# A change to a kernel

A Trainium2 kernel in raw Bass for eight cores. Each change is traced through the code before it is run; then its result is given, and at the end why.

## The inputs

The reference program's inputs, by name, type and shape, before any split over the cores:

~~~text
x: float32 [32, 100, 512]
ctx_4096: float32 [32, 1444, 512]
L0_attn_attn_qkvw: float32 [512, 1536]
L0_attn_attn_qkvb: float32 [1536]
L0_attn_attn_ow: float32 [512, 512]
L0_attn_attn_ob: float32 [512]
L0_xattn_wq: float32 [512, 512]
L0_xattn_wk: float32 [128, 512]
L0_xattn_wv: float32 [128, 512]
L0_xattn_wo: float32 [512, 512]
L0_xattn_ln_w: float32 [512]
L0_ffn_gate_wq: int32 [1792, 512]
L0_ffn_gate_scale: float32 [1792]
L0_ffn_up_wq: int32 [1792, 512]
L0_ffn_up_scale: float32 [1792]
L0_ffn_down_wq: int32 [512, 1792]
L0_ffn_down_scale: float32 [512]
~~~

## The kernel

This version passes the check below. Parts that the changes do not touch are left out, as marked.

~~~python
from contextlib import ExitStack
import concourse.bass as bass
from concourse import mybir
F32 = mybir.dt.float32
F32R = mybir.dt.float32r
I32 = mybir.dt.int32
ALU = mybir.AluOpType
ACT = mybir.ActivationFunctionType
AX = mybir.AxisListType
CORES, ALL_BATCHES = 8, 32
BATCH, SEQ, HID = ALL_BATCHES // CORES, 100, 512
TOK = BATCH * SEQ
CTX = 1444
HEADS, HD = 32, 16
KV = 8
REP = HEADS // KV
FFN = 1792
EARLY = 12
P = 128
CH = HID // P
EPS = 1e-5
SCALE = 0.25
VW = HD + 1
UN = [484, 480, 480]
UNITS = len(UN)
U0 = [sum(UN[:u]) for u in range(UNITS)]
UT = 4
KTN = [UN[k // UT] // UT for k in range(UNITS * UT)]
KT = len(KTN)
K0 = [sum(KTN[:k]) for k in range(KT)]
KTW, UW = max(KTN), max(UN)
TERMS = 3
STACK = TERMS * HD
PAIRS = 2
HALVES = KV // (2 * PAIRS)
GROUPS = 2 * PAIRS
PARTS = BATCH * HALVES
COLS = 2 * REP * SEQ
FULL, REST = divmod(COLS, P)
PER_PAIR = FULL * UNITS + 1
MAXIMA = PAIRS * PER_PAIR
UR = CTX // UNITS + 1
R0 = [0, UR, CTX - UR]
REST_COLS = (2 * UNITS - 1) * REST
MROW_DMAS = 2 * (PAIRS + 1)
KST_DMAS = 2 * TERMS
QST_DMAS = 2 * TERMS + TERMS
def triple(nc, out, lhs, rhs):
    last = None
    for n, ((ah, al), (bh, bl)) in enumerate(zip(lhs, rhs)):
        nc.tensor.matmul(out, ah, bh, start=n == 0, stop=False)
        nc.tensor.matmul(out, ah, bl, start=False, stop=False)
        last = nc.tensor.matmul(out, al, bh, start=False, stop=n == len(lhs) - 1)
    return last
def load_key_stacks(queue, keys, kparts, part, loaded):
    for group in range(2):
        for r, kind in enumerate((0, 0, 1)):
            at = STACK * group + HD * r
            src = kparts[kind].rearrange("(h a g d) k -> h g d a k", h=HALVES, a=PAIRS, g=2)
            queue.dma_start(keys[at:at + HD].bitcast(F32), src[part, group]).then_inc(loaded, 16)
def load_query_stacks(queue, queries, rest_queries, qparts, b, loaded):
    for group in range(2):
        for r, kind in enumerate((0, 1, 0)):
# ... lines 64 to 76 left out
def maximum(n):
    h, rest = divmod(n, MAXIMA)
    pair, rest = divmod(rest, PER_PAIR)
# ... lines 80 to 86 left out
        at = (UNITS - 1 - unit) * REST
# ... lines 88 to 95 left out
class Ring:
# ... lines 97 to 99 left out
    def bank(self, name):
        return self.uses[name] % self.banks
    def before(self, name):
# ... lines 103 to 108 left out
def encode_schedule():
    steps = [("inputs", 0), ("weights", 0, 0), ("inputs", 1), ("weights", 0, 1), ("weights", 1)]
    taken = 0
    reduced = 0
    queried = 0
    unread = []
    def maxima(count):
        nonlocal reduced
        end = min(reduced + count, MAXIMA)
        steps.extend([("max", n) for n in range(reduced, end)])
        if reduced < end == MAXIMA:
            steps.append(("turn_maxima", 0))
        reduced = end
    def read():
# ... lines 123 to 143 left out
    def early_queries():
# ... lines 145 to 167 left out
    for b in range(BATCH):
# ... lines 169 to 188 left out
        if b > 0:
            steps += [("normed_turned", b - 1)]
# ... lines 191 to 197 stand in the diff
    chunks(1)
    maxima(TAIL[1])
    steps += [("project", b)]
# ... lines 201 to 204 left out
    maxima(TAIL[3])
    steps += [("rms", b)]
    chunks(CHUNKS)
# ... lines 208 to 221 stand in the diff
    QUAD = (0, 2, 1, 3)
    CX = SPLIT_AHEAD + 1
    CF = 5
    with ExitStack() as ctx:
        def sb(name, shape, dt):
# ... lines 227 to 234 stand in the diff
        lnw_b = sb("lnw_b", [SEQ, HID], F32)
        ident = sb("ident", [P, P], F32)
# ... lines 237 to 252 stand in the diff
        otok = sb("otok", [SEQ, HID], F32)
        hn = otok
        oT_h = sb("oT_h", [P, CH, SEQ], F32R)
        oT_l = sb("oT_l", [P, CH, SEQ], F32R)
        q0_h, q0_l = oT_h, oT_l
        pmax = sb("pmax", [P, PAIRS, FULL, UNITS], F32)
# ... lines 259 to 268 stand in the diff
        rstd = sb("rstd", [SEQ, 1], F32)
        x1 = sb("x1", [SEQ, 2, HID], F32)
# ... lines 271 to 280 left out
        ps_x = ctx.enter_context(nc.psum_tensor("e_ps_x", [P, 2, 512], F32))
# ... lines 282 to 313 left out
        x_read = [sem(f"x_read{i}") for i in range(2)]
# ... lines 315 to 322 left out
        ssq_done = sem("ssq_done")
        me_done = sem("me_done")
# ... lines 325 to 332 stand in the diff
        qst0_ready = sem("qst0_ready")
        kst0_in = sem("kst0_in")
        qst0_in = sem("qst0_in")
        nmax_done = sem("nmax_done")
        mhi_done = sem("mhi_done")
# ... lines 338 to 344 stand in the diff
        CTX_HALF = 4
        def half_of(piece, h):
# ... lines 347 to 359 left out
        def wait_full(engine, step):
            engine.wait_ge(x_full[ring.bank(step)], ring.count(step))
        def wait_read(engine, step):
            engine.wait_ge(x_read[ring.bank(step)], ring.count(step))
# ... lines 364 to 367 left out
        def _(sp):
# ... lines 369 to 400 left out
            for step, *at in schedule:
# ... lines 402 to 425 left out
                elif step == "early_queries" and at[0] == CH - 1:
                    for m in range(CH):
                        wait_read(sp, ("early_queries", m))
                    for part, q in enumerate((q0_h, q0_l)):
                        sp.dma_start(qparts[part, 0].rearrange("c p t -> p c t"), q[:, :, :].bitcast(F32)).then_inc(q0_sent, 16)
                elif step == "load_queries":
                    sp.wait_ge(q0_sent, 2 * 16)
                    sp.wait_ge(qst0_ready, 2)
                    load_query_stacks(nc.sync, qst0, qrest0, qparts, 0, qst0_in)
                elif step == "turn_maxima":
# ... lines 436 to 452 stand in the diff
                i = ring.bank(step)
                if ring.before(step) > 0:
                    pe.wait_ge(x_read[i], ring.before(step))
# ... lines 456 to 460 left out
            def features(step, slot, tokens=slice(0, TOK)):
                out, full = use(step)
                some_features(out[:, tokens], step[1], slot, tokens).then_inc(full, 1)
# ... lines 464 to 471 left out
            def scores(b, n):
# ... lines 473 to 485 left out
            def turn(step):
# ... lines 487 to 502 left out
            def tokens(step):
# ... lines 504 to 537 left out
            for s in schedule:
# ... lines 539 to 557 left out
                elif step == "tokens_turned":
                    wait_read(pe, ("tokens", at[0], 1))
                    turn_rows(s, otok)
                elif step == "project":
                    wait_read(pe, ("tokens_turned", at[0]))
                    hidden(s, [(oT_h[:, c, :], oT_l[:, c, :]) for c in range(CH)], 1)
# ... lines 564 to 573 stand in the diff
                elif step == "max":
                    if at[0] == 0:
                        pe.wait_ge(kst0_in, 16 * KST_DMAS)
                        pe.wait_ge(qst0_in, 16 * QST_DMAS)
                    _, pair, tile, unit = maximum(at[0])
                    out, full = use(s)
                    scores_to_reduce(nc, out, qst0[:, pair, :], qrest0[:, pair, :], kst0[:, pair, :], tile, unit).then_inc(full, 1)
# ... lines 581 to 593 left out
        def _(act):
# ... lines 595 to 602 left out
            def turn(step):
# ... lines 604 to 608 left out
            for s in schedule:
# ... lines 610 to 658 left out
                elif step == "tokens_turned":
                    wait_full(act, s)
                    if at[0] > 0:
                        wait_full(act, ("project", at[0] - 1))
                    if at[0] == 2:
                        act.wait_ge(q0_sent, 2 * 16)
                    nc.scalar.copy(oT_h[:, :, :], tokens4(ps_x[:, ring.bank(s), :])).then_inc(oT_high, 1)
                elif step == "norm":
                    act.wait_ge(x1_done, at[0] + 1)
                    if at[0] > 0:
                        wait_full(act, ("normed_turned", at[0] - 1))
                    nc.scalar.activation(hn[:, :], x1[:, at[0] % 2, :], ACT.Square, scale=HID ** -0.5,
                                         accum_out=ssq[:, :]).then_inc(ssq_done, 1)
# ... lines 672 to 680 stand in the diff
                    nc.scalar.mul(q0_h[:, at[0], :], ps_x[:, ring.bank(s), 0:SEQ], SCALE).then_inc(q0_high, 1)
        @block.vector
        def _(dve):
            def weights(piece, *half):
                slot = piece % 2
                for h in half or range(2):
                    n = half_of(piece, h)
                    dve.wait_ge(w_high, n + 1)
                    nc.vector.tensor_tensor(w_l[:, slot, 2 * h:2 * h + 2, :], stage[:, n % 2, :].rearrange("p (c n) -> p c n", c=2),
                                            w_h[:, slot, 2 * h:2 * h + 2, :].bitcast(F32), ALU.subtract).then_inc(w_split, 1)
# ... lines 691 to 703 left out
            def turn(step):
# ... lines 705 to 709 left out
            def tokens(step):
# ... lines 711 to 721 left out
            for s in schedule:
# ... lines 723 to 777 left out
                elif step == "norm":
                    b = at[0]
                    dve.wait_ge(rstd_done, b + 1)
                    nc.vector.tensor_scalar(x1[:, b % 2, :], x1[:, b % 2, :], mv[:, 0:1], rstd[:, :], ALU.subtract, ALU.mult).then_inc(x1_done, 1)
                elif step == "rms":
                    b = at[0]
                    dve.wait_ge(rrms_done, b + 1)
                    if b > 0:
                        wait_full(dve, ("normed_turned", b - 1))
                    nc.vector.scalar_tensor_tensor(hn[:, :], x1[:, b % 2, :], rrms[:, :], lnw_b[:, :], ALU.mult, ALU.mult).then_inc(hn_done, 1)
                elif step == "normed_turned":
# ... lines 789 to 800 stand in the diff
                    nc.vector.scalar_tensor_tensor(q0_l[:, m, :], ps_x[:, ring.bank(s), 0:SEQ], SCALE, q0_h[:, m, :].bitcast(F32),
                                                   ALU.mult, ALU.subtract).then_inc(x_read[ring.bank(s)], 1)
                elif step == "max":
                    n = at[0]
                    _, pair, tile, unit = maximum(n)
                    scores = ps_x[:, ring.bank(s), :]
                    wait_full(dve, s)
                    if tile < FULL:
                        nc.vector.reduce_max(pmax[:, pair, tile, unit:unit + 1], scores[:, 0:UN[unit]], AX.X).then_inc(x_read[ring.bank(s)], 1)
# ... lines 810 to 829 left out
        def _(pool):
# ... lines 831 to 837 left out
            for step, *at in schedule:
# ... lines 839 to 853 left out
                elif step == "ctx_read":
# ... lines 855 to 859 left out
                    nc.gpsimd.tensor_tensor(kp_l[:, u % 2, 0:w], kp_l[:, u % 2, 0:w], kp_h[:, u % 2, 0:w].bitcast(F32),
                                            ALU.subtract).then_inc(kp_low, 1)
                elif step == "early_keys":
                    pool.wait_ge(w_split, 2 * len(pieces) + 1)
                    nc.gpsimd.memset(kst0[:, :, :].bitcast(F32), 1.0).then_inc(kst0_ready, 1)
                    pool.wait_ge(in_split, 2)
                    wait_read(pool, ("queries", CH - 1))
# ... lines 867 to 872 stand in the diff
                    pool.wait_ge(xb_in[b % 2], 16 * (b // 2 + 1))
                    nc.gpsimd.tensor_tensor(xb[:, b % 2, :], xb[:, b % 2, :], bout_b[:, :], ALU.add).then_inc(xb_done, 1)
                elif step == "project":
# ... lines 876 to 880 left out
                elif step == "norm":
                    b = at[0]
                    pool.wait_ge(ssq_done, b + 1)
# ... lines 884 to 890 stand in the diff
        def sem(name):
            return ctx.enter_context(nc.semaphore("c_" + name))
        HH = GROUPS * REP
# ... lines 894 to 900 stand in the diff
                                                          (("gate", gate_in), ("up", up_in), ("down", down_in))]
        STAGES = 3
        LOW_AT, FLAG_AT = 7 * KT + 4, 7 * KT + 9
        def square_at(i):
            return 8 + (i - CH) * 19 // 10
        def to_keep(i):
            kind, at, _ = PIECES[i]
            return kind == "wo" or kind != "down" and at < EARLY
        def kept(i):
# ... lines 910 to 916 stand in the diff
        pmax = sb("pmax", [P, 2, PAIRS, FULL, UNITS], F32)
        prest = sb("prest", [UNITS * REST, 2, PAIRS], F32)
        nmax = sb("nmax", [P, PAIRS * FULL], F32)
        nrest = sb("nrest", [PAIRS, REST], F32)
        mrow_h = sb("mrow_h", [PAIRS * FULL, P], F32R)
        mrow_l = sb("mrow_l", [PAIRS * FULL, P], F32R)
        mrest_h = sb("mrest_h", [PAIRS, REST], F32R)
        mrest_l = sb("mrest_l", [PAIRS, REST], F32R)
# ... lines 925 to 931 left out
        x1 = sb("x1", [SEQ, HID], F32)
# ... lines 933 to 938 left out
        stage = sb("stage", [P, STAGES, HID], I32)
        squares = sb("squares", [P, HID], F32)
        size = sb("size", [P, TILES * 3], F32)
        size_col = sb("size_col", [P, 1], F32)
# ... lines 943 to 948 stand in the diff
        ps_pv = ctx.enter_context(nc.psum_tensor("c_ps_pv", [P, 512], F32))
# ... lines 950 to 957 stand in the diff
        nmax_done = sem("nmax_done")
# ... lines 959 to 963 left out
        mrow_in = sem("mrow_in")
# ... lines 965 to 973 left out
        x1_in_sb = sem("x1_in")
# ... lines 975 to 988 left out
        size_most_done = sem("size_most_done")
# ... lines 990 to 996 stand in the diff
        def maxima_of(s):
            return next((h for h in range(1, PARTS) if taken_by(s - 2) < MAXIMA * (h + 1) <= taken_by(s - 1)), None)
        def step_work(s):
            h, k = divmod(s, KT)
            now = [("max", n) for n in taken(s)]
            parts = [now[0:1], now[1:2], now[2:3], now[3:]]
            if maxima_of(s):
                parts[1] = parts[1] + [("turn", maxima_of(s))]
            if k == 1 and h > 0:
                parts[2] = [("out", h - 1)] + parts[2]
            if h % HALVES == 0 and h > 0 and k in AFTER:
                parts[2] = [(AFTER[k], h // HALVES - 1)] + parts[2]
            if s in (LOW_AT, FLAG_AT):
                parts[2] = parts[2] + [("low" if s == LOW_AT else "flag", 0)]
            return parts
# ... lines 1012 to 1018 stand in the diff
        def load_piece(queue, i):
            kind, at, src = PIECES[i]
            if kind == "wo":
                queue.dma_start(stage[:, i % STAGES, :].bitcast(F32), wo[:, at, :]).then_inc(piece_in[i % STAGES], 16)
            else:
                queue.dma_start(stage[:, i % STAGES, :], src[at]).then_inc(piece_in[i % STAGES], 16)
        block = ctx.enter_context(nc.Block())
        @block.sync
        def _(sp):
            def load_keys(h):
                b, part = divmod(h, HALVES)
                if h >= SLOTS:
                    for i in range(PAIRS):
# ... lines 1032 to 1037 stand in the diff
                    for i in range(PAIRS):
                        sp.wait_ge(st_full[i], KT * HALVES * (b - QB + 1))
                load_query_stacks(nc.sync, qst[b % QB], qrest[b % QB], qparts, b, qst_in[b % QB])
            def load_maxima(h):
                b, part = divmod(h, HALVES)
                sp.wait_ge(mx_read, place["turn", h] + 1)
                sp.wait_ge(mrest_done, h)
                load_maxima_rows(nc.sync, qst[b % QB], part, (mrow_h, mrest_h), (mrow_l, mrest_l), mrow_in)
            def load_x1(b):
                if b > 0:
                    sp.wait_ge(mx_read, place["proj", b - 1] + 1)
                sp.dma_start(x1[:, :], x1_in[b]).then_inc(x1_in_sb, 16)
            def load_pieces(pieces):
                for i in pieces:
# ... lines 1052 to 1060 stand in the diff
            for h in range(PARTS):
                if h > 0 and h + SLOTS - 1 < PARTS:
                    load_keys(h + SLOTS - 1)
# ... lines 1064 to 1076 left out
        def _(pe):
            def to_bank(use):
                i = place[use]
                if i >= MX:
                    pe.wait_ge(mx_read, i - MX + 1)
                return i % MX
            def take_maximum(n):
                h, pair, tile, unit = maximum(n)
                b, part = divmod(h, HALVES)
                if n % MAXIMA == 0:
                    if b > 0:
                        pe.wait_ge(qst_in[b % QB], 16 * QST_DMAS * loads(b, QB))
                    pe.wait_ge(kst_in[h % SLOTS], 16 * KST_DMAS * loads(h, SLOTS))
                bank = to_bank(("max", n))
                if n % MAXIMA == 0 and h < SLOTS:
                    pe.wait_ge(k_ones[h], 1)
                rows = slice(0, P if b < QB else 2 * STACK)
# ... lines 1094 to 1099 stand in the diff
                nc.tensor.transpose(ps_mx[0:PAIRS * FULL, bank, 0:P], nmax[:, :], ident[:, :])
                nc.tensor.transpose(ps_mx[0:PAIRS, bank, P:P + UNITS * REST], prest[:, h % 2, :],
# ... lines 1102 to 1109 stand in the diff
                    done = nc.tensor.matmul(ps_st[0:KTN[k], pair, group, 0:REP * SEQ], kst[h % SLOTS][:, pair, K0[k]:K0[k] + KTN[k]],
                                            qst[h // HALVES % QB][:, h % HALVES * PAIRS + pair, group * REP * SEQ:(group + 1) * REP * SEQ],
                                            start=True, stop=True)
                done.then_inc(st_full[pair], 1)
            def values(s):
                h, k = divmod(s, KT)
                b, part = divmod(h, HALVES)
# ... lines 1117 to 1124 left out
            def turn_outputs(h):
# ... lines 1126 to 1135 left out
            def turn_tokens(b):
                pe.wait_ge(mx_read, place["out", HALVES * b + HALVES - 1] + 1)
                turn_rows(("o_turned", b), otok[:, :, :].rearrange("p a n -> p (a n)"), oT_full)
            def project(b):
                pe.wait_ge(mx_read, place["o_turned", b] + 1)
# ... lines 1141 to 1145 left out
            def turn_normed(b):
                pe.wait_ge(x2_done, b + 1)
# ... lines 1148 to 1157 stand in the diff
                    scores(s, 0)
                for kind, at in parts[0] + parts[1]:
                    fill[kind](at)
# ... lines 1161 to 1200 left out
        def _(dve):
            def take_maximum(n):
                h, pair, tile, unit = maximum(n)
# ... lines 1204 to 1207 left out
                if tile < FULL:
                    out, scores = pmax[:, h % 2, pair, tile, unit:unit + 1], ps_mx[:, bank, 0:UN[unit]]
                else:
                    out, scores = prest[:, h % 2, pair:pair + 1], ps_mx[0:UNITS * REST, bank, 0:UR]
                nc.vector.reduce_max(out, scores, AX.X).then_inc(mx_read, 1)
                if n % MAXIMA == MAXIMA - 1:
                    dve.wait_ge(mx_read, place["max", n] + 1)
                    if h > 1:
# ... lines 1216 to 1221 stand in the diff
                rest = ps_mx[0:PAIRS, bank, P:P + UNITS * REST].rearrange("p (u c) -> p c u", u=UNITS)
                dve.wait_ge(m_full, h)
                if h > 1:
                    dve.wait_ge(mrow_in, 16 * MROW_DMAS * (h - 1))
                nc.vector.tensor_copy(mrow_h[:, :], turned).then_inc(mhi_done, 1)
# ... lines 1227 to 1229 left out
                nc.vector.tensor_tensor(mrow_l[:, :], turned, mrow_h[:, :].bitcast(F32), ALU.subtract).then_inc(mx_read, 1)
# ... lines 1231 to 1233 left out
            def outputs(h):
# ... lines 1235 to 1240 left out
                b, part = divmod(h, HALVES)
# ... lines 1242 to 1246 left out
            def split_turned(step, full, high_done, high, low):
# ... lines 1248 to 1252 left out
                nc.vector.tensor_tensor(low, turned, high.bitcast(F32), ALU.subtract).then_inc(mx_read, 1)
            def split_tokens(b):
                if b > 0:
                    dve.wait_ge(proj_full, b)
# ... lines 1257 to 1262 stand in the diff
                dve.wait_ge(x1_in_sb, 16 * (b + 1))
                nc.vector.tensor_tensor(x2[:, b, :], ps_mx[0:SEQ, place["proj", b] % MX, :], x1[:, :], ALU.add).then_inc(mx_read, 1)
                dve.wait_ge(mx_read, place["proj", b] + 1)
                nc.vector.bn_stats(stats[:, :], x2[:, b, :]).then_inc(stats_done, 1)
# ... lines 1267 to 1270 left out
            def norm(b):
                dve.wait_ge(rstd_done, b + 1)
                nc.vector.tensor_scalar(x2[:, b, :], x2[:, b, :], mv[:, 0:1], rstd[:, :], ALU.subtract, ALU.mult).then_inc(x2_done, 1)
# ... lines 1274 to 1276 left out
            def low_parts_flag(_):
                dve.wait_ge(size_in, 16)
# ... lines 1279 to 1287 stand in the diff
        def _(pool):
            identity(nc, pool, ident[:, :], zeroed).then_inc(const_done, 1)
# ... lines 1290 to 1292 left out
            for slot in range(2, SLOTS):
                nc.gpsimd.memset(kst[slot][2 * STACK:P].bitcast(F32), 1.0).then_inc(k_ones[slot], 1)
                pool.wait_ge(k_ones[slot], 1)
            for b in range(1, QB):
                nc.gpsimd.memset(qrest[b][:, :, :].bitcast(F32), 0.0).then_inc(q_zeroed[b], 1)
                nc.gpsimd.memset(qst[b][:, :, :].bitcast(F32), 0.0).then_inc(q_zeroed[b], 1)
            def keep(i):
# ... lines 1300 to 1305 stand in the diff
                piece = stage[:, i % STAGES, :].bitcast(F32)
                nc.gpsimd.tensor_copy(wo_h[:, at, :], piece).then_inc(wo_high, 1)
                pool.wait_ge(wo_high, at + 1)
                nc.gpsimd.tensor_tensor(wo_l[:, at, :], piece, wo_h[:, at, :].bitcast(F32), ALU.subtract).then_inc(piece_kept, 1)
# ... lines 1310 to 1321 left out
                if to_keep(i):
                    keep(i)
# ... lines 1324 to 1330 stand in the diff
        def sem(name):
            return ctx.enter_context(nc.semaphore("f_" + name))
        TILES = FFN // P
        PIECES = 3
        STAGES = 4
        WEIGHTS = []
        for tile in range(TILES):
            WEIGHTS.append(("down", tile))
            late = EARLY + tile // 2
            if late < TILES:
# ... lines 1341 to 1347 stand in the diff
        gs = sb("gs", [P, TILES], F32)
        us = sb("us", [P, TILES], F32)
        ds = sb("ds", [SEQ, HID], F32)
# ... lines 1351 to 1390 left out
                return late_h[:, ("gate", "up").index(kind), tile - EARLY, :]
            return (gate_h if kind == "gate" else up_h)[:, tile, :]
# ... lines 1393 to 1396 left out
            return range(ready["down", tile] - 1, ready.get(("down", tile + 1), len(WEIGHTS) + 1) - 1)
# ... lines 1398 to 1431 left out
        def _(pe):
            def tiles(low):
# ... lines 1434 to 1438 left out
                def features(out, tile, piece):
                    w_high, w_low = weights(tile, piece)
                    for c in range(CH):
                        cols = slice(c * P, (c + 1) * P)
                        nc.tensor.matmul(out, w_high[:, cols], x2T_h[:, c, :], start=c == 0, stop=False)
                        done = nc.tensor.matmul(out, w_high[:, cols], x2T_l[:, c, :], start=False, stop=not low and c == CH - 1)
                        if low:
                            done = nc.tensor.matmul(out, w_low[:, cols], x2T_h[:, c, :], start=False, stop=c == CH - 1)
                    return done
# ... lines 1448 to 1452 left out
                def outputs(tile):
                    w_high, w_low = weights(tile, 2)
                    pe.wait_ge(hid_split, tile + 1)
                    for b in range(BATCH):
                        tokens = slice(b * SEQ, (b + 1) * SEQ)
                        first, last = tile == 0, tile == TILES - 1
# ... lines 1459 to 1549 left out
def program(nc, x, xT, ctxT, wqkv, bqk, bv, wout, bout, wqT, lnw, wkvT, head_mask, wo, gate, gscale, up, uscale, down, dscale, y):
    def scratch(name, shape, dt):
        return nc.dram_tensor(name, shape, dt, kind="Internal").ap()
    x1 = scratch("x1_scratch", (BATCH, SEQ, HID), F32)
    qparts = scratch("qparts_scratch", (2, BATCH, CH, P, SEQ), F32)
    kparts = scratch("kparts_scratch", (BATCH, 2, P, CTX), F32)
    low = scratch("low_scratch", (P, 1), F32)
    with ExitStack() as ctx:
        def sb(name, shape, dt):
            return ctx.enter_context(nc.sbuf_tensor(name, shape, dt))
        vaug = sb("vaug", [KTW, BATCH, KT, KV, VW], F32)
        with ExitStack() as before:
# ... lines 1562 to 1567 stand in the diff
            xT_f = early("e_xT_f", [P, CH, TOK])
            bv_b = early("e_bv_b", [SEQ, HID])
            bqk_b = early("e_bqk_b", [P, 2 * CH])
            mask = early("e_mask", [P, 2])
# ... lines 1572 to 1586 stand in the diff
    from concourse.bass_utils import run_bass_kernel_spmd
    a = {name: np.asarray(value) for name, value in inputs.items()}
# ... lines 1589 to 1591 left out
    x, ctx = a["x"], a["ctx_4096"]
# ... lines 1593 to 1608 left out
        "gate": a["L0_ffn_gate_wq"].reshape(tiles, P, CH, P).transpose(0, 3, 2, 1).reshape(tiles, P, HID),
        "gscale": a["L0_ffn_gate_scale"].reshape(tiles, P).T,
        "up": a["L0_ffn_up_wq"].reshape(tiles, P, CH, P).transpose(0, 3, 2, 1).reshape(tiles, P, HID),
        "uscale": a["L0_ffn_up_scale"].reshape(tiles, P).T,
        "down": a["L0_ffn_down_wq"].T.reshape(tiles, P, HID),
# ... lines 1614 to 1617 left out
    for name, value in {**per_core, **shared}.items():
        for core in range(CORES):
            maps[core][name] = np.ascontiguousarray(value[core] if name in per_core else value)
        args.append(nc.dram_tensor(name, maps[0][name].shape, mybir.dt.from_np(value.dtype), kind="ExternalInput").ap())
    args.append(nc.dram_tensor("y", (BATCH, SEQ, HID), F32, kind="ExternalOutput").ap())
# ... lines 1623 to 1625 left out
~~~

## The check

Each version is built for the chip and then run in the instruction-level simulator with its race detector on. The run must end, and the outputs must be finite and agree with the reference within bounds. A version can fail by a data race, a semaphore race, a deadlock, NaN or inf, wrong values, a read of memory that it has not written, or a refusal by the build. The simulator fills memory that was never written with NaN and refuses most reads of bytes that still belong to an earlier tile.

## Change 1, to the kernel above

~~~diff
--- before.py
+++ after.py
@@ -191,7 +191,7 @@
         if b == 1:
             steps.append(("early_keys",))
     b = BATCH - 1
-    steps += [("tokens", b, 0), ("tokens", b, 1)]
+    steps += [("tokens", b, 0), ("tokens", b, 1), ("second_keys",)]
     chunks(1)
     maxima(TAIL[0])
     steps += [("tokens_turned", b)]
@@ -208,14 +208,13 @@
     read()
     maxima(TAIL[4])
     steps += [("ctx_turned", BATCH * UNITS - 1), ("normed_turned", b)]
-    for m in range(CH):
-        steps.append(("query_parts", m))
-        maxima(-(-(MAXIMA - reduced) // (CH - m)))
+    assert reduced == MAXIMA
     return steps
-def encode(nc, x, xT, ctxT, wqkv, bqk, bv, wout, bout, wqT, lnw, wkvT, head_mask, stage, xT_f, bv_b, bqk_b, mask, vaug, kst0, qst0, qrest0, x1_out, qparts, kparts):
+def encode(nc, x, xT, ctxT, wqkv, bqk, bv, wout, bout, wqT, lnw, wkvT, head_mask, stage, xT_f, bv_b, bqk_b, mask, prob, xT_h, xT_l, w_h, w_l, xb,
+           vaug, kst0, kst1, qst0, qrest0, mrow_h, mrow_l, mrest_h, mrest_l, kst1_in, kst1_ones, mrow_in, x1_out, qparts, kparts):
     schedule = encode_schedule()
     ring = Ring([s for s in schedule if s[0] in ("keys", "queries", "values", "turn", "tokens", "tokens_turned", "project",
-                                                "normed_turned", "query_parts", "ctx_turned", "early_queries", "max", "turn_maxima")], 2)
+                                                "normed_turned", "ctx_turned", "early_queries", "max", "turn_maxima")], 2)
     CTX_UNITS = BATCH * UNITS
     HALF_HEADS = HEADS // 2
     QUADS = HALF_HEADS // 4
@@ -227,8 +226,6 @@
             return ctx.enter_context(nc.sbuf_tensor("e_" + name, shape, dt))
         def sem(name):
             return ctx.enter_context(nc.semaphore("e_" + name))
-        w_h = sb("w_h", [P, 2, CH, HID], F32R)
-        w_l = sb("w_l", [P, 2, CH, HID], F32R)
         wkv_h = sb("wkv_h", [P, CH, 2 * P], F32R)
         wkv_l = sb("wkv_l", [P, CH, 2 * P], F32R)
         bout_b = sb("bout_b", [SEQ, HID], F32)
@@ -237,16 +234,10 @@
         zeros = sb("zeros", [1, P], F32)
         half = sb("half", [SEQ, 1], F32)
         eps = sb("eps", [SEQ, 1], F32)
-        xT_h = sb("xT_h", [P, CH, TOK], F32R)
-        xT_l = sb("xT_l", [P, CH, TOK], F32R)
-        xb = sb("xb", [SEQ, 2, HID], F32)
         qT = sb("qT", [P, CH, TOK], F32)
         kdiag = sb("kdiag", [P, CH, 2, TOK], F32)
-        q_h = kdiag[:, :, 0, :].bitcast(F32R)
-        q_l = qT
         vself = sb("vself", [SEQ, BATCH, HEADS, VW], F32)
         smax = sb("smax", [SEQ, 2, HALF_HEADS], F32)
-        prob = sb("prob", [SEQ, 2, HALF_HEADS, SEQ], F32)
         pT = sb("pT", [SEQ, 2, 4, SEQ], F32)
         oT = sb("oT", [P, 2, 4 * SEQ], F32)
         rsum = sb("rsum", [SEQ, HEADS], F32)
@@ -259,10 +250,6 @@
         prest = sb("prest", [UNITS * REST, PAIRS], F32)
         nmax = sb("nmax", [P, PAIRS * FULL], F32)
         nrest = sb("nrest", [PAIRS, REST], F32)
-        mrows = prob[0:PAIRS * FULL, 0, :, :].rearrange("p h k -> p (h k)").bitcast(F32R)
-        mrow_h, mrow_l = mrows[:, 0:P], mrows[:, P:2 * P]
-        mrest_h = sb("mrest_h", [PAIRS, REST], F32R)
-        mrest_l = sb("mrest_l", [PAIRS, REST], F32R)
         stats = sb("stats", [SEQ, 6], F32)
         mv = sb("mv", [SEQ, 2], F32)
         ve = sb("ve", [SEQ, 1], F32)
@@ -325,8 +312,6 @@
         rrms_done = sem("rrms_done")
         hn_done = sem("hn_done")
         hT_high = sem("hT_high")
-        q_high = sem("q_high")
-        q_sent = sem("q_sent")
         q0_high = sem("q0_high")
         q0_sent = sem("q0_sent")
         kst0_ready = sem("kst0_ready")
@@ -338,7 +323,6 @@
         nrest_done = sem("nrest_done")
         mrest_high = sem("mrest_high")
         mrest_done = sem("mrest_done")
-        mrow_in = sem("mrow_in")
         pieces = [wqkv[:, :, HID:2 * HID], wqkv[:, :, 0:HID], wqkv[:, :, 2 * HID:3 * HID], wout, wqT]
         before = [None, None, ("keys", CH - 1), ("queries", CH - 1), ("values", BATCH - 1)]
         first_use = {("keys", 0): 0, ("queries", 0): 1, ("values", 0): 2, ("project", 0): 3, ("early_queries", 0): 4}
@@ -436,17 +420,12 @@
                     wait_read(sp, ("turn_maxima", 0))
                     sp.wait_ge(mrest_done, 1)
                     load_maxima_rows(nc.sync, qst0, 0, (mrow_h, mrest_h), (mrow_l, mrest_l), mrow_in)
-                elif step == "query_parts":
-                    m = at[0]
-                    wait_read(sp, ("query_parts", m))
-                    for part, q in enumerate((q_h[:, m].bitcast(F32), q_l[:, m, :])):
-                        sp.dma_start(qparts[part, 1:, m].rearrange("b p t -> p b t"), q[:, SEQ:TOK].rearrange("p (b t) -> p b t", t=SEQ)
-                                     ).then_inc(q_sent, 16)
+                elif step == "second_keys":
+                    wait_full(sp, ("turn", BATCH - 1, 1, QUADS - 1))
+                    load_key_stacks(nc.sync, kst1, kparts[0], 1, kst1_in)
             for i in range(2):
                 sp.wait_ge(x1_sent[i], 16 * (BATCH // 2))
                 sp.wait_ge(kp_sent[i], 2 * 16 * (CTX_UNITS // 2))
-            sp.wait_ge(q_sent, 2 * 16 * CH)
-            sp.wait_ge(mrow_in, 16 * MROW_DMAS)
         @block.tensor
         def _(pe):
             def use(step):
@@ -564,10 +543,6 @@
                 elif step == "normed_turned":
                     pe.wait_ge(hn_done, at[0] + 1)
                     turn_rows(s, hn)
-                elif step == "query_parts":
-                    for b in range(1, BATCH):
-                        wait_read(pe, ("normed_turned", b))
-                    features(s, 0, slice(SEQ, TOK))
                 elif step == "early_queries":
                     wait_read(pe, ("normed_turned", 0))
                     features(s, 0, batch(0))
@@ -672,9 +647,6 @@
                 elif step == "normed_turned":
                     wait_full(act, s)
                     nc.scalar.copy(xT_h[:, :, batch(at[0])], tokens4(ps_x[:, ring.bank(s), :])).then_inc(hT_high, 1)
-                elif step == "query_parts":
-                    wait_full(act, s)
-                    nc.scalar.mul(q_h[:, at[0], SEQ:TOK], ps_x[:, ring.bank(s), SEQ:TOK], SCALE).then_inc(q_high, 1)
                 elif step == "early_queries":
                     wait_full(act, ("project", 1))
                     wait_full(act, s)
@@ -789,12 +761,6 @@
                     dve.wait_ge(hT_high, at[0] + 1)
                     nc.vector.tensor_tensor(xT_l[:, :, batch(at[0])], tokens4(ps_x[:, ring.bank(s), :]),
                                             xT_h[:, :, batch(at[0])].bitcast(F32), ALU.subtract).then_inc(x_read[ring.bank(s)], 1)
-                elif step == "query_parts":
-                    m = at[0]
-                    dve.wait_ge(q_high, m + 1)
-                    nc.vector.scalar_tensor_tensor(q_l[:, m, SEQ:TOK], ps_x[:, ring.bank(s), SEQ:TOK], SCALE,
-                                                   q_h[:, m, SEQ:TOK].bitcast(F32), ALU.mult, ALU.subtract
-                                                   ).then_inc(x_read[ring.bank(s)], 1)
                 elif step == "early_queries":
                     m = at[0]
                     dve.wait_ge(q0_high, m + 1)
@@ -867,6 +833,9 @@
                     wait_read(pool, ("values", BATCH - 1))
                     nc.gpsimd.memset(qst0[:, :, :].bitcast(F32), 0.0).then_inc(qst0_ready, 1)
                     nc.gpsimd.memset(qrest0[:, :, :].bitcast(F32), 0.0).then_inc(qst0_ready, 1)
+                elif step == "second_keys":
+                    wait_full(pool, ("turn", BATCH - 1, 1, QUADS - 1))
+                    nc.gpsimd.memset(kst1[2 * STACK:P].bitcast(F32), 1.0).then_inc(kst1_ones, 1)
                 elif step == "scores" and at[1] == 1:
                     b = at[0]
                     pool.wait_ge(const_in, 3 * 16)
@@ -884,7 +853,7 @@
                     nc.gpsimd.tensor_tensor(me[:, :], ssq[:, :], eps[:, :], ALU.add).then_inc(me_done, 1)
                     pool.wait_ge(me_done, b + 1)
                     nc.gpsimd.tensor_tensor(rrms[:, :], me[:, :], half[:, :], ALU.pow).then_inc(rrms_done, 1)
-def attend(nc, vaug, kst0, qst0, qrest0, qparts, kparts, x1_in, wo, gate_in, up_in, down_in, size_scratch, x2, x2T_h, x2T_l, gate_h, up_h, low_flag):
+def attend(nc, vaug, kst0, kst1, qst0, qrest0, kst1_in, kst1_ones, first_mrow_in, xT_h, xT_l, wq_h, wq_l, qparts, kparts, x1_in, wo, gate_in, up_in, down_in, size_scratch, x2, x2T_h, x2T_l, gate_h, up_h, low_flag):
     with ExitStack() as ctx:
         def sb(name, shape, dt):
             return ctx.enter_context(nc.sbuf_tensor("c_" + name, shape, dt))
@@ -894,7 +863,7 @@
         SLOTS = 3
         STEPS = PARTS * KT
         LEAD = 5
-        LATE = 1
+        AHEAD = 8
         QB = 2
         TILES = FFN // P
         PIECES = [("wo", c, None) for c in range(CH)] + [(kind, tile, src) for tile in range(TILES) for kind, src in
@@ -910,7 +879,7 @@
             return sum(to_keep(n) for n in range(i + 1))
         LARGE = float(2 ** 23)
         MX = 3
-        kst = [kst0] + [sb(f"kst{i}", [P, PAIRS, CTX], F32R) for i in range(1, SLOTS)]
+        kst = [kst0, kst1] + [sb(f"kst{i}", [P, PAIRS, CTX], F32R) for i in range(2, SLOTS)]
         qst = [qst0] + [sb(f"qst{b}", [P, KV // 2, COLS], F32R) for b in range(1, QB)]
         qrest = [qrest0] + [sb(f"qrest{b}", [P, KV // 2, REST_COLS], F32R) for b in range(1, QB)]
         prob = sb("prob", [KTW, 2, GROUPS, REP * SEQ], F32)
@@ -943,6 +912,7 @@
         size_row = sb("size_row", [1, P], F32)
         size_most = sb("size_most", [1, 1], F32)
         ident = sb("ident", [P, P], F32)
+        q_h, q_l = x2T_h, x2T_l
         zeros = qrest0[0:1, :, :].rearrange("p a n -> p (a n)")
         ps_st = ctx.enter_context(nc.psum_tensor("c_ps_st", [P, PAIRS, 2, 512], F32))
         ps_mx = ctx.enter_context(nc.psum_tensor("c_ps_mx", [P, MX, 512], F32))
@@ -950,8 +920,11 @@
         zeroed = sem("zeroed")
         const_done = sem("const_done")
         q_zeroed = [sem(f"q_zeroed{b}") for b in range(QB)]
-        k_ones = [sem(f"k_ones{i}") for i in range(SLOTS)]
-        kst_in = [sem(f"kst_in{i}") for i in range(SLOTS)]
+        k_ones = [None, kst1_ones] + [sem(f"k_ones{i}") for i in range(2, SLOTS)]
+        kst_in = [sem("kst_in0"), kst1_in] + [sem(f"kst_in{i}") for i in range(2, SLOTS)]
+        f_full = sem("f_full")
+        q_high = sem("q_high")
+        q_sent = sem("q_sent")
         qst_in = [sem(f"qst_in{b}") for b in range(QB)]
         mx_full = sem("mx_full")
         mx_read = sem("mx_read")
@@ -990,7 +963,7 @@
         low_flag_done = sem("low_flag_done")
         def taken_by(s):
             if s < KT - LEAD:
-                return MAXIMA + max(0, -(-(s + 1 - LATE) * MAXIMA // (KT - LEAD - LATE)))
+                return MAXIMA + AHEAD + max(0, -(-(s + 1) * (MAXIMA - AHEAD) // (KT - LEAD)))
             return min(PARTS * MAXIMA, MAXIMA + -(-(s + 1 + LEAD) * MAXIMA // KT))
         def taken(s):
             return range(taken_by(s - 1), taken_by(s))
@@ -1012,7 +985,10 @@
         AFTER = {2: "o_turned", 4: "proj", 6: "norm", 7: "x2_turned"}
         NO_BANK = ("norm", "low", "flag")
         last = [("out", PARTS - 1)] + [(kind, BATCH - 1) for kind in AFTER.values()]
-        in_turn = [use for s in range(STEPS) for part in step_work(s) for use in part] + last
+        first = []
+        for m in range(CH):
+            first += [("features", m)] + [("max", MAXIMA + m * AHEAD // CH + n) for n in range(AHEAD // CH)]
+        in_turn = first + [use for s in range(STEPS) for part in step_work(s) for use in part] + last
         place = {use: i for i, use in enumerate(use for use in in_turn if use[0] not in NO_BANK)}
         def loads(n, slots):
             return n // slots + (n % slots > 0)
@@ -1032,6 +1008,8 @@
                         sp.wait_ge(st_full[i], KT * (h - SLOTS + 1))
                 load_key_stacks(nc.sync, kst[h % SLOTS], kparts[b], part, kst_in[h % SLOTS])
             def load_queries(b):
+                if b == 1:
+                    sp.wait_ge(q_sent, 2 * 16 * CH)
                 if b < QB:
                     sp.wait_ge(q_zeroed[b], 2)
                 else:
@@ -1052,9 +1030,15 @@
                     if i >= STAGES:
                         sp.wait_ge(piece_kept, i - STAGES + 1)
                     load_piece(nc.sync, i)
-            load_keys(1)
+            def send_queries(m):
+                sp.wait_ge(mx_read, place["features", m] + 1)
+                for part, q in enumerate((q_h, q_l)):
+                    sp.dma_start(qparts[part, 1:, m].rearrange("b p t -> p b t"),
+                                 q[:, m, SEQ:TOK].bitcast(F32).rearrange("p (b t) -> p b t", t=SEQ)).then_inc(q_sent, 16)
             load_pieces(range(STAGES))
             load_keys(2)
+            for m in range(CH):
+                send_queries(m)
             load_queries(1)
             load_x1(0)
             load_pieces(range(STAGES, STAGES + CH))
@@ -1094,6 +1078,11 @@
                 at = part * PAIRS + pair
                 scores_to_reduce(nc, ps_mx[:, bank, :], qst[b % QB][rows, at, :], qrest[b % QB][rows, at, :], kst[h % SLOTS][rows, pair, :],
                                  tile, unit).then_inc(mx_full, 1)
+            def features(m):
+                bank = to_bank(("features", m))
+                at = slice(m * P, (m + 1) * P)
+                triple(nc, ps_mx[:, bank, 0:TOK - SEQ], [(wq_h[:, c, at], wq_l[:, c, at]) for c in range(CH)],
+                       [(xT_h[:, c, SEQ:TOK], xT_l[:, c, SEQ:TOK]) for c in range(CH)]).then_inc(f_full, 1)
             def turn_maxima(h):
                 pe.wait_ge(nmax_done, h)
                 bank = to_bank(("turn", h))
@@ -1102,8 +1091,11 @@
                                     ident[0:UNITS * REST, 0:UNITS * REST]).then_inc(m_full, 1)
             def scores(s, pair):
                 h, k = divmod(s, KT)
-                if k == 0 and pair == 0 and h > 0:
-                    pe.wait_ge(mrow_in, 16 * MROW_DMAS * h)
+                if k == 0 and pair == 0:
+                    if h == 0:
+                        pe.wait_ge(first_mrow_in, 16 * MROW_DMAS)
+                    else:
+                        pe.wait_ge(mrow_in, 16 * MROW_DMAS * h)
                 if s > 0:
                     pe.wait_ge(exp_done[pair], s)
                 for group in range(2):
@@ -1148,10 +1140,12 @@
                 turn_rows(("x2_turned", b), x2[:, b, :], x2T_full)
             def nothing(at):
                 pass
-            fill = {"max": take_maximum, "turn": turn_maxima, "out": turn_outputs, "o_turned": turn_tokens, "proj": project,
+            fill = {"features": features, "max": take_maximum, "turn": turn_maxima, "out": turn_outputs, "o_turned": turn_tokens, "proj": project,
                     "x2_turned": turn_normed, "norm": nothing, "low": nothing, "flag": nothing}
             pe.wait_ge(const_done, 3)
             nc.tensor.matmul(ps_pv[:, 0:REP * SEQ], zeros[:, 0:P], zeros[:, 0:REP * SEQ], start=True, stop=True)
+            for kind, at in first:
+                fill[kind](at)
             for s in range(STEPS + 1):
                 parts = step_work(s) if s < STEPS else [[]] * 4
                 if s < STEPS:
@@ -1216,6 +1210,13 @@
                         dve.wait_ge(m_full, h - 1)
                     nc.vector.tensor_reduce(nmax[:, :].rearrange("p (a t) -> p a t", a=PAIRS), pmax[:, h % 2], AX.X, ALU.max,
                                             negate=True).then_inc(nmax_done, 1)
+            def split_features(m):
+                scores = ps_mx[:, place["features", m] % MX, 0:TOK - SEQ]
+                dve.wait_ge(f_full, m + 1)
+                nc.vector.tensor_scalar(q_h[:, m, SEQ:TOK], scores, SCALE, None, ALU.mult).then_inc(q_high, 1)
+                dve.wait_ge(q_high, m + 1)
+                nc.vector.scalar_tensor_tensor(q_l[:, m, SEQ:TOK], scores, SCALE, q_h[:, m, SEQ:TOK].bitcast(F32),
+                                               ALU.mult, ALU.subtract).then_inc(mx_read, 1)
             def split_maxima(h):
                 bank = place["turn", h] % MX
                 turned = ps_mx[0:PAIRS * FULL, bank, 0:P]
@@ -1257,6 +1258,8 @@
                 split_turned(("o_turned", b), oT_full, oT_high, oT_h[:, :, :], oT_l[:, :, :])
             def split_normed(b):
                 tokens = slice(b * SEQ, (b + 1) * SEQ)
+                if b == 0:
+                    dve.wait_ge(q_sent, 2 * 16 * CH)
                 split_turned(("x2_turned", b), x2T_full, x2T_high, x2T_h[:, :, tokens], x2T_l[:, :, tokens])
             def residual(b):
                 dve.wait_ge(proj_full, b + 1)
@@ -1279,9 +1282,8 @@
                 nc.vector.reduce_max(size_most[:, :], size_row[:, :], AX.X).then_inc(size_most_done, 1)
                 dve.wait_ge(size_most_done, 1)
                 nc.vector.tensor_scalar(low_flag[:, :], size_most[:, :], LARGE, None, ALU.is_gt).then_inc(low_flag_done, 1)
-            read = {"max": take_maximum, "turn": split_maxima, "out": outputs, "o_turned": split_tokens, "proj": residual,
+            read = {"features": split_features, "max": take_maximum, "turn": split_maxima, "out": outputs, "o_turned": split_tokens, "proj": residual,
                     "norm": norm, "x2_turned": split_normed, "low": low_parts, "flag": low_parts_flag}
-            nc.vector.memset(kst[1][2 * STACK:P].bitcast(F32), 1.0).then_inc(k_ones[1], 1)
             for kind, at in in_turn:
                 read[kind](at)
         @block.gpsimd
@@ -1300,6 +1302,8 @@
                 kind, at, _ = PIECES[i]
                 pool.wait_ge(piece_in[i % STAGES], 16 * (i // STAGES + 1))
                 if kind != "wo":
+                    if at == 0:
+                        pool.wait_ge(f_full, CH)
                     high = gate_h if kind == "gate" else up_h
                     nc.gpsimd.tensor_copy(high[:, at, :], stage[:, i % STAGES, :]).then_inc(piece_kept, 1)
                     return
@@ -1324,7 +1328,7 @@
             for b in range(BATCH):
                 if before_piece(b) == len(PIECES):
                     deviation(b)
-def feed_forward(nc, y, x2, x2T_h, x2T_l, gate_h, up_h, low_flag, gate_in, gscale, up_in, uscale, down_in, dscale, y_out):
+def feed_forward(nc, y, down_h, x2, x2T_h, x2T_l, gate_h, up_h, low_flag, gate_in, gscale, up_in, uscale, down_in, dscale, y_out):
     with ExitStack() as ctx:
         def sb(name, shape, dt):
             return ctx.enter_context(nc.sbuf_tensor("f_" + name, shape, dt))
@@ -1341,7 +1345,6 @@
                 WEIGHTS.append((("gate", "up")[tile % 2], late))
         ready = {weight: n + 1 for n, weight in enumerate(WEIGHTS)}
         stage = sb("stage", [P, STAGES, HID], I32)
-        down_h = sb("down_h", [P, TILES, HID], F32R)
         late_h = sb("late_h", [P, 2, TILES - EARLY, HID], F32R)
         raw = sb("raw", [P, 2, PIECES, HID], I32)
         lows = sb("lows", [P, 2, PIECES, HID], F32R)
@@ -1562,6 +1565,7 @@
             def early(name, shape):
                 return before.enter_context(nc.sbuf_tensor(name, shape, F32))
             y_sb = early("y_sb", [SEQ, BATCH, HID])
+            down_h = before.enter_context(nc.sbuf_tensor("f_down_h", [P, FFN // P, HID], F32R))
         with ExitStack() as before:
             stage = early("e_stage", [P, 2, 2 * HID])
             early("e_unused", [P, PAIRS * CTX - 2 * 2 * HID])
@@ -1572,15 +1576,36 @@
         kst0 = sb("kst0", [P, PAIRS, CTX], F32R)
         qst0 = sb("qst0", [P, KV // 2, COLS], F32R)
         qrest0 = sb("qrest0", [P, KV // 2, REST_COLS], F32R)
-        encode(nc, x, xT, ctxT, wqkv, bqk, bv, wout, bout, wqT, lnw, wkvT, head_mask, stage, xT_f, bv_b, bqk_b, mask, vaug, kst0, qst0, qrest0, x1, qparts, kparts)
+        mrow_h = sb("mrow0_h", [PAIRS * FULL, P], F32R)
+        mrow_l = sb("mrow0_l", [PAIRS * FULL, P], F32R)
+        mrest_h = sb("mrest0_h", [PAIRS, REST], F32R)
+        mrest_l = sb("mrest0_l", [PAIRS, REST], F32R)
+        with ExitStack() as before:
+            prob = early("e_prob", [SEQ, 2, HEADS // 2, SEQ])
+        kst1 = sb("kst1", [P, PAIRS, CTX], F32R)
+        kst1_in = ctx.enter_context(nc.semaphore("kst1_in"))
+        kst1_ones = ctx.enter_context(nc.semaphore("kst1_ones"))
+        mrow_in = ctx.enter_context(nc.semaphore("mrow0_in"))
+        with ExitStack() as before:
+            xT_h = before.enter_context(nc.sbuf_tensor("e_xT_h", [P, CH, TOK], F32R))
+            xT_l = before.enter_context(nc.sbuf_tensor("e_xT_l", [P, CH, TOK], F32R))
+            w_h = before.enter_context(nc.sbuf_tensor("e_w_h", [P, 2, CH, HID], F32R))
+            w_l = before.enter_context(nc.sbuf_tensor("e_w_l", [P, 2, CH, HID], F32R))
+            xb = early("e_xb", [SEQ, 2, HID])
+        gate_h = sb("gate_h", [P, EARLY, HID], F32R)
+        up_h = sb("up_h", [P, EARLY, HID], F32R)
+        with ExitStack() as before:
+            early("e_over", [P, 2 * CH * TOK + 4 * CH * HID + 2 * HID - 2 * EARLY * HID])
+            encode(nc, x, xT, ctxT, wqkv, bqk, bv, wout, bout, wqT, lnw, wkvT, head_mask, stage, xT_f, bv_b, bqk_b, mask, prob, xT_h, xT_l,
+                   w_h, w_l, xb, vaug, kst0, kst1, qst0, qrest0, mrow_h, mrow_l, mrest_h, mrest_l, kst1_in, kst1_ones, mrow_in,
+                   x1, qparts, kparts)
         x2 = sb("x2", [SEQ, BATCH, HID], F32)
         x2T_h = sb("x2T_h", [P, CH, TOK], F32R)
         x2T_l = sb("x2T_l", [P, CH, TOK], F32R)
-        gate_h = sb("gate_h", [P, EARLY, HID], F32R)
-        up_h = sb("up_h", [P, EARLY, HID], F32R)
         low_flag = sb("low_flag", [1, 1], I32)
-        attend(nc, vaug, kst0, qst0, qrest0, qparts, kparts, x1, wo, gate, up, down, low, x2, x2T_h, x2T_l, gate_h, up_h, low_flag)
-        feed_forward(nc, y_sb, x2, x2T_h, x2T_l, gate_h, up_h, low_flag, gate, gscale, up, uscale, down, dscale, y)
+        attend(nc, vaug, kst0, kst1, qst0, qrest0, kst1_in, kst1_ones, mrow_in, xT_h, xT_l, w_h[:, 0], w_l[:, 0], qparts, kparts, x1, wo,
+               gate, up, down, low, x2, x2T_h, x2T_l, gate_h, up_h, low_flag)
+        feed_forward(nc, y_sb, down_h, x2, x2T_h, x2T_l, gate_h, up_h, low_flag, gate, gscale, up, uscale, down, dscale, y)
 def kernel(**inputs):
     import numpy as np
     import concourse.bacc as bacc
~~~

### Trace

1. Hunks in order.
 - Schedule: adds `second_keys` in the tail, drops `query_parts`, asserts `reduced == MAXIMA`.
 - `encode`: `prob`, `xT_h`, `xT_l`, `w_h`, `w_l`, `xb`, mrow/mrest tiles and `mrow_in` become arguments. `q_h`, `q_l`, `q_high`, `q_sent` and the last SP waits on `q_sent` and `mrow_in` go.
 - SP and Pool: `second_keys` loads `kst1` and sets its ones rows.
 - `attend`: `kst1` passed in, `features` steps on the `ps_mx` ring, `AHEAD` 8, `q_h, q_l = x2T_h, x2T_l`, new waits on `f_full`, `q_sent`, `first_mrow_in`.
 - `feed_forward`: `down_h` passed in.
 - `program`: a new overlay of SBUF regions.

2. Early counts. COLS = 2*4*100 = 800, so FULL = 6 and REST = 32. PER_PAIR = 19 and MAXIMA = 38. Does `assert reduced == MAXIMA` hold? The `TAIL` values are left out. The removed loop took any remainder, so this cannot be settled from the printed lines and nothing rests on it.

3. `taken_by`: s = -1 gives 38+8 = 46; s = 0 gives 46+ceil(30/7) = 51; s = 6 gives 76; s = 7 gives 38+ceil(13*38/12) = 80. `first` takes 2 maxima after each of 4 features, n = 38..45. `taken(0)` starts at 46, so nothing is taken twice.

4. Ring in `attend`: `place["features", 0]` is 0, then max 38 and 39 at 1 and 2, then features 1 at place 3 in bank 0, where PE waits `mx_read` >= 1. `split_features` increments `mx_read` once, after its second read of the bank. DVE walks the same `in_turn`. The bank accounting agrees. `f_full` is separate, so `mx_full` counts only maxima. Operands are legal: DVE reads one PSUM tensor and writes SBUF, and 300 columns fit one bank.

5. Does PE have `kst1` for max 38 (h = 1)? It waits `kst_in[1]`, now `kst1_in`, for 16*6*1 = 96; `load_key_stacks` issues 2*3 DMAs, 96. `k_ones[1]` is `kst1_ones`, incremented once by Pool. The old `load_keys(1)` and DVE memset are removed together, so the two do not double.

6. `q_sent`: 4 features times 2 DMAs times 16 = 128, which `load_queries(1)` and `split_normed(0)` await with `2 * 16 * CH`. That closes both the DRAM read of `qparts` and the reuse of `x2T_h`. The removed `mrow_in` drain in `encode` reappears as PE's `first_mrow_in` wait before the first `scores`. The mrow sources are now persistent tiles.

7. Do gate weights overwrite features' operands? `gate_h` and `up_h` overlay `xT_h`, `xT_l`, `w_h`, `w_l`. Pool's `if at == 0: pool.wait_ge(f_full, CH)` stands before the first tensor_copy to either. Pool processes pieces in order, so that closes it. wqT is piece 4, slot 4 % 2 = 0, which agrees with `w_h[:, 0]`.

8. Sizes of the overlays, in fp32 words per partition. xT_h + xT_l = 3200, w_h + w_l = 8192, xb = 1024, total 12416. gate_h + up_h = 12288, and `e_over` is 128: equal. y_sb + down_h = 2048+7168 = 9216, over kst0 2888 + qst0 3200 + qrest0 640 + mrow 256 + mrest 64 + kst1 2888 = 9936: inside and dead by then.

9. Next overlay: `prob` is allocated in its own `with`, freed, and `kst1` takes its place. `prob` holds 2*16*100 = 3200 words. `kst1` holds 2*1444 = 2888 words. Where does the next tile, `xT_h`, begin? Memory returns on leaving the context, so after `kst1` it begins at word 2888 of the former `prob` region. No filler of 312 words stands there; the kst0 overlay has `e_unused` and the gate overlay has `e_over`, but both pad the other direction. So `prob` words 2888..3199 share bytes with `xT_h` words 0..311.

10. Which elements? 2888 - 1600 = 1288 lies in half 1: head slot 12 from column 88, and slots 13 to 15, on partitions 0..99. On the other side that is `xT_h[0:100, 0, 0:312]`: chunk 0, tokens of batches 0, 1, 2 and 12 of batch 3.

11. Are the lives disjoint? Before the change `prob` and `xT_h` were separate `sb` tiles in `encode`. Inside the loop over `b`, `normed_turned` of `b - 1` writes `xT_h[:, :, batch(b-1)]`, and for `b` below 3 the attention of batch b + 1 uses `prob` after that. `("turn", BATCH - 1, 1, QUADS - 1)` shows that `prob` half 1 lives to batch 3. Normed batches 1 to 3 must live until `features` in `attend`, which reads `xT_h[:, c, SEQ:TOK]`. So the lives overlap.

12. Does any wait order the two? The printed ACT copy for `normed_turned` waits only `wait_full(act, s)`; that is the turn of `hn`, which covers PE's earlier turns of `prob` but no later use of it. The DVE subtraction, which waits `hT_high`, learns of no later use either. PE's turns of `prob` and its reads of `xT_h` are guarded for their own tiles. Some orders may arise by PE's program order or by ring waits, yet a PE read of one tile against an ACT write of the other is not guarded by name. The exact softmax waits are in left-out lines.

13. Consequence if some schedule does happen to be ordered: normed batch 1 is written at iteration 2, and probabilities of batch 3 half 1, an iteration later, land on `xT_h[0:100, 0, 100:200]`. On a chip the queries for batch 1 would be finite but wrong; the simulator would likely refuse the read.

14. `second_keys` itself: SP and Pool both wait for the last PE turn of `prob`, so the kst1 load over the first 2888 words follows those reads. `kst1` does not reach the tail. The remaining fault is the 312-word tail alone.

15. Ranking. The overlap is certain from 3200 against 2888. Unsynchronised accesses to those bytes by ACT, DVE and PE should be reported first as a data race; a refused read of bytes last written as `prob` is the alternative should all of them be ordered indirectly. The hidden `TAIL` assertion is a lesser risk. The forecast is a failure by a data race between `prob` half 1 and `xT_h`.

Verdict before the run: it fails with a data race (chance of passing: 10 in 100).

### Result

The version failed with a data race.

~~~text
RaceCondition: Single-core race (core 0)
READ(e_xT_h) without proper synchronization with prior op WRITE(e_prob) which is DVE instruction #86, but this READ is only synchronized with DVE instructions through #84.
Prior Instruction I-2131 : DVE TensorTensor wait:S[e_x_full1]>=18 out=[dt.float32@e_prob_set+2400:[[3200, 100], [1, 800]]] in=[dt.float32@e_ps_s_set+1024:[[2048, 100], [512, 2], [1, 400]], dt.float32@e_smax_set+24:[[32, 100], [1, 8], [0, 100]]] op=AluOpType.subtract  update:S[e_s_read]++1
Current Instruction I-1100 :  PE Matmult wait:S[e_x_read1]>=26 out=[dt.float32@e_ps_x_set+512:[[1024, 128], [1, 100]]] in=[dt.float32r@e_xT_h_set:[[1600, 128], [1, 100]], dt.float32r@e_w_h_set+384:[[4096, 128], [1, 128]]] start_tensor_calc=True stop_tensor_calc=False tile_size=(128, 128) tile_position=(0, 0) 
~~~

## Trying a fix

Step 9 found it: DVE #86 writes `e_prob` words 2400 to 3199; I-1100 reads `e_xT_h` words 0 to 99, `prob` words 2888 to 2987, synchronized only through #84. A repair needs 312 words between; the mrow and mrest tiles supply 320 without adding space.

~~~diff
--- before.py
+++ after.py
@@ -1577,11 +1577,11 @@
         qst0 = sb("qst0", [P, KV // 2, COLS], F32R)
         qrest0 = sb("qrest0", [P, KV // 2, REST_COLS], F32R)
+        with ExitStack() as before:
+            prob = early("e_prob", [SEQ, 2, HEADS // 2, SEQ])
+        kst1 = sb("kst1", [P, PAIRS, CTX], F32R)
         mrow_h = sb("mrow0_h", [PAIRS * FULL, P], F32R)
         mrow_l = sb("mrow0_l", [PAIRS * FULL, P], F32R)
         mrest_h = sb("mrest0_h", [PAIRS, REST], F32R)
         mrest_l = sb("mrest0_l", [PAIRS, REST], F32R)
-        with ExitStack() as before:
-            prob = early("e_prob", [SEQ, 2, HEADS // 2, SEQ])
-        kst1 = sb("kst1", [P, PAIRS, CTX], F32R)
         kst1_in = ctx.enter_context(nc.semaphore("kst1_in"))
         kst1_ones = ctx.enter_context(nc.semaphore("kst1_ones"))
~~~

`kst1` plus the four tiles take 2888 + 320 = 3208 words, so `xT_h` starts past the 3200 of `prob`, and the space total is unchanged. `y_sb` and `down_h`, 9216 words, still end inside `kst1`, which ends at 9616. The new overlap is the mrow tiles on the tail of `prob`; they are likely written only after `turn_maxima`, which PE runs after its last turn of `prob`. The earlier view lay in half 0. A second hidden race is the main risk. Chance of passing: 77 in 100.

The patched version failed with a data race.

~~~text
RaceCondition: Serialization hazard (Pool instruction with Q7 core 6 writing SBUF partitions 96-111 then Pool instruction with Q7 core 0 writing SBUF partitions 96-111): the earlier instruction is Pool instruction #110 and engine Pool is only synchronized with Pool instructions through #107 when the current instruction issues; two Q7 cores both reading, or both writing, the same 16 SBUF partitions at the same time can corrupt data and hang the Pool engine (seen on trn2 hardware). Make the Pool engine wait for the earlier instruction's completion before it issues the current one.
Earlier instruction:
I-2542 :  PL TensorTensor wait:S[e_act_high]>=35 out=[dt.float32r@e_cx_l_set+484:[[2420, 128], [1, 480]]] in=[dt.float32@e_cx_f_set+484:[[2420, 128], [1, 480]], dt.float32@e_cx_h_set+484:[[2420, 128], [1, 480]]] op=AluOpType.subtract  update:S[e_cx_split]++1
Current instruction:
[cut]
~~~

### A second try, on top of the first

The first fault is gone; one that it hid now shows. Pool TensorTensor #110 writes `e_cx_l` from partition 0, so Q7 core 6 writes 96 to 111. The current instruction is cut, but core 0 writing 96 to 111 means an operand starting at partition 96. That fits the `memset` of `kst1[2 * STACK:P]` that the change added to Pool's `second_keys`, since 2 * STACK = 96. What Pool has waited for, its `wait_full` included, orders Pool only through #107. The next Pool instruction likely needs a wait too. A repair can order both neighbours or leave the Q7 cores out. DVE had this memset before the change, so a DVE branch at `second_keys`, with the same wait for the last turn of `prob`, needs no count from left-out lines. The slot memsets in `attend` already have a `k_ones` wait after them.

~~~diff
--- before.py
+++ after.py
@@ -752,4 +752,7 @@
                     dve.wait_ge(rstd_done, b + 1)
                     nc.vector.tensor_scalar(x1[:, b % 2, :], x1[:, b % 2, :], mv[:, 0:1], rstd[:, :], ALU.subtract, ALU.mult).then_inc(x1_done, 1)
+                elif step == "second_keys":
+                    wait_full(dve, ("turn", BATCH - 1, 1, QUADS - 1))
+                    nc.vector.memset(kst1[2 * STACK:P].bitcast(F32), 1.0).then_inc(kst1_ones, 1)
                 elif step == "rms":
                     b = at[0]
@@ -834,7 +837,4 @@
                     nc.gpsimd.memset(qst0[:, :, :].bitcast(F32), 0.0).then_inc(qst0_ready, 1)
                     nc.gpsimd.memset(qrest0[:, :, :].bitcast(F32), 0.0).then_inc(qst0_ready, 1)
-                elif step == "second_keys":
-                    wait_full(pool, ("turn", BATCH - 1, 1, QUADS - 1))
-                    nc.gpsimd.memset(kst1[2 * STACK:P].bitcast(F32), 1.0).then_inc(kst1_ones, 1)
                 elif step == "scores" and at[1] == 1:
                     b = at[0]
~~~

DVE has no Q7 cores, so the reported pair goes. `kst1_ones` still gets one count, which PE awaits in `attend`. The memset covers partitions 96 to 127, apart from the key DMA on 0 to 95, and follows the last PE turn of `prob`. No new wait cycle appears, as that turn stands earlier in the schedule. The risk is another hidden race in the later `features`, `q_sent` or `gate_h` overlays, or an access to `prob` in left-out lines. Chance of passing: 73 in 100.

The patched version passed the check.

The run confirms the patch, though not on a chip: it cures both reported faults and keeps the new layout. It gives up only Pool as the engine for the ones rows; DVE now takes a wait and a memset in its queue. Which wait it is that "orders Pool only through #107" is left open, and the need of a wait before the next Pool instruction is inferred. The line of the current instruction was cut from the second message; that it is the `kst1` memset follows from its start partition, and from the pass once that memset alone had left Pool. That the maxima tiles follow the last use of `prob` was guessed from left-out lines; the check reports no race there.

## Why change 1 failed

A tile allocated after a closed scope starts where the scope's first tile started, and the tile after it starts where the new tile ends, not where the larger tile it replaced ended. The allocations in the code show this, and the first message bears it out. Before the change `prob` and `xT_h` were separate `sb` tiles with their own space, so waits for each tile by itself were enough.

The fault is not only one of the detector: the bytes are the same by the code, so scores written there while normed tokens are still to be read would replace them. Which batches meet depends on schedule lines that are left out.

The second fault has another rule. In a Pool compute instruction the Q7 cores are counted from the operand's start partition, and, as the Trainium skill's page "GPSIMD Engine Reference" says, consecutive Pool instructions are no barrier between cores. Before the change DVE, which has no Q7 cores, set these rows of `kst[1]`.

The trace in hindsight. Step 9 decided the first fault, with 3200 against 2888 words and a 312-word tail.

Step 9 is false in one place: `e_over` is said to "pad the other direction". It pads after the later, smaller tiles (12288 words against 12416 early ones, filler 128), which is the kind of filler missing after `kst1`.

Step 14 is false where it says "The remaining fault is the 312-word tail alone". It checked the `second_keys` memset against the reads of `prob`, and not against the Pool instructions beside it; the second run failed on Q7 cores there. Step 5 likewise counted the increments of `kst1_ones` and left aside that the memset had moved from DVE to Pool.

Step 2 left `TAIL` open; the program was built and simulated, so `assert reduced == MAXIMA` held. Step 12 looked mostly at the ACT write of `xT_h`; the first message names a DVE write of `prob` and a PE read of batch 0's columns, which fits `early_queries`, a reader that steps 11 to 13 did not name. Step 13's wrong values were not seen in a run.

To carry over. When a smaller tile is allocated over a larger one whose scope was closed for reuse, compare both sizes in words and find which tile lies on the larger one's tail while it is still in use. When a compute instruction is added to Pool or moved there, compare its operands' start partitions with those of the Pool instructions before and after it.
